# A change to a kernel

A Trainium2 kernel in raw Bass. Each change is traced through the code before it is run; then its result is given, and at the end why.

## The inputs

From the reference program:

~~~python
kernel_name = 'mk_gnn_resnorm_d2_gnn_r8_94ab34'
~~~

The reference program's inputs, by name, type and shape:

~~~text
x: float32 [6250, 128]
src: int32 [100000]
dst: int32 [100000]
edge_type_32: int32 [100000]
edge_weight1: float32 [100000, 1]
L0_gnn_weight: float32 [8, 128, 128]
L0_gnn_w_comp: float32 [32, 8]
L0_gnn_loop_weight: float32 [128, 128]
L0_gnn_h_bias: float32 [128]
L1_gnn_theta_w: float32 [128, 128]
L1_gnn_phi_w: float32 [128, 128]
L1_gnn_fc1_w: float32 [128, 128]
L1_gnn_bn0_g: float32 [128]
L1_gnn_bn0_b: float32 [128]
L1_gnn_bn1_g: float32 [128]
L1_gnn_bn1_b: float32 [128]
~~~

## The kernel

This version passes the check below. Parts that the changes do not touch are left out, as marked.

~~~python
from contextlib import ExitStack
import concourse.bass as bass
from concourse import mybir
P = 128
F32 = mybir.dt.float32
BF16 = mybir.dt.bfloat16
I32 = mybir.dt.int32
ALU = mybir.AluOpType
ACT = mybir.ActivationFunctionType
AX = mybir.AxisListType
EPS = 1e-5
D = 128
TILE = 128
TPC = 4
CHUNK = TILE * TPC
CPG = 4
TPG = TPC * CPG
TPP = TPG // 2
GROUP = CHUNK * CPG
TNODES = 128
TNODES_BITS = 7
WIN = 80
TWIN = 24
WPB = 4
TPR = 8
ROW = TPR * TILE
SPAN = 1 << 13
def take(eng, sem, n=1):
    eng.wait_ge(sem, n)
    eng.sem_inc(sem, -n)
# ... lines 31 to 37 left out
def gnn_kernel(nc, x, src, dst, etype, norm, weight, w_comp, loop_w, h_bias,
# ... lines 39 to 41 left out
    R, B = w_comp.shape
    NW = (N + TNODES - 1) // TNODES
    NXW = (N + WIN - 1) // WIN
    NTW = (N + TWIN - 1) // TWIN
    LASTN = N - (NW - 1) * TNODES
    NBU = (NW + WPB - 1) // WPB
    NWP = NBU * WPB
    NG = (E + GROUP - 1) // GROUP
    NCH = NG * CPG
    NT = NG * TPG
    NR = NT // TPR
# ... lines 53 to 57 left out
    ZW = B * TWIN
    EVEN, ODD = NG - NG // 2, NG // 2
    assert NG % 2 == 1 and NBU % 2 == 1 and NW % 2 == 1
    assert 0 < LASTC <= CHUNK and NR * TPR == NT and FULLR == NR - 1 == WHOLE + 1 and LEDGE and NW > (NBU - 1) * WPB
    assert TPC * TPR == 2 * TPG and NC == NG // 2 + 1 and NR == (NC - 1) * TPC + 2
# ... lines 63 to 68 left out
    with ctx:
        atab = nc.dram_tensor("atab", [(NW + 1) * TNODES, 3 * D], BF16, kind="Internal").ap()
        btab = nc.dram_tensor("btab", [(NW + 1) * TNODES, D], F32, kind="Internal").ap()
        digits_d = nc.dram_tensor("digits_d", [2, NT * TILE], BF16, kind="Internal").ap()
        bounds_d = nc.dram_tensor("bounds_d", [NR, TPR // TPC], I32, kind="Internal").ap()
        firsts_d = nc.dram_tensor("firsts_d", [NR, TPR], I32, kind="Internal").ap()
        reaches_d = nc.dram_tensor("reaches_d", [NR, TPR], I32, kind="Internal").ap()
# ... lines 76 to 78 left out
        ACC = sb("ACC", [P, NWP * TNODES])
        iota_w = sb("iota_w", [P, TNODES])
# ... lines 81 to 91 left out
        normT = sb("normT", [P, NC * TPC * TPR])
# ... lines 93 to 102 left out
        G = sb("G", [P, 2, TPG, D])
# ... lines 104 to 106 left out
        oh_lo = sb("oh_lo", [P, 2, TPC, TNODES], BF16)
        oh_hi = sb("oh_hi", [P, 2, TPC, NW], BF16)
        small = sb("small", [P, 64])
        theta_s = sb("theta_s", [P, D])
        phi_s = sb("phi_s", [P, D])
        fc1_s = sb("fc1_s", [P, D])
        thph = sb("thph", [P, 2 * D])
        center = sb("center", [P, D])
        ctab = sb("ctab", [P, 3 * D])
        ssq = sb("ssq", [P, NWP])
        fc1T = sb("fc1T", [P, D])
        fc1sT = sb("fc1sT", [P, D])
        shift_row = sb("shift_row", [P, D])
        floor_row = sb("floor_row", [P, D])
        diag = sb("diag", [P, D])
        diag_t = sb("diag_t", [P, D])
        loop_s = sb("loop_s", [P, D])
        bn_in = sb("bn_in", [P, 5])
        stats = sb("stats", [P, 2 * CPG, 6])
        moments = sb("moments", [P, NG // 2 + 2 * CPG, 3])
        pair_mv = sb("pair_mv", [P, 2])
        ln_st = sb("ln_st", [P, NWP, 3])
        ln_mv = sb("ln_mv", [P, NWP, 2])
        ln_r = sb("ln_r", [P, NWP])
        rcnt = sb("rcnt", [P, NWP])
        cnt = sb("cnt", [P, NWP])
        cnt1 = sb("cnt1", [P, NWP])
        ln_b = sb("ln_b", [P, NWP])
        xn = sb("xn", [P, 2, WPB * D])
# ... lines 136 to 142 stand in the diff
            at[0] += n
            assert at[0] <= BIG_N
            return BIG[:, at[0] - n:at[0]]
        stage = part(2 * GROUP).rearrange("p (s n) -> p s n", s=2)
        R2 = part(CPG * CHUNK).rearrange("p (s q d) -> p s q d", s=CPG, q=TPC)
        oh3 = part(GROUP)
        digits = oh3[0:2, :].bitcast(BF16).rearrange("p (s n) -> p s n", s=2)
        oh3 = oh3[:, 0:CPG * TPC * WIN].rearrange("p (s q n) -> p s q n", s=CPG, q=TPC)
        ast = part(WPB * 3 * D).bitcast(BF16).rearrange("p (s w a d) -> p s w a d", s=2, w=WPB, a=3)
        aw = part(CPG * 3 * D // 2).bitcast(BF16).rearrange("p (s a d) -> p s a d", s=CPG, a=3)
        awx = part(3 * D // 2).bitcast(BF16).rearrange("p (a d) -> p a d", a=3)
        at[0] = 2 * GROUP + CPG * CHUNK + GROUP
        XS = part(NWP * D).rearrange("p (w d) -> p w d", d=D)
        XC = part(WPB * D).rearrange("p (w d) -> p w d", d=D)
        square = R2[:, 0:3, :, :]
        hot = G[:, :, :, :].rearrange("p s t d -> p s (t d)")
# ... lines 159 to 165 stand in the diff
        basis = part(B * D).rearrange("p (k f) -> p k f", k=B)
        rel_oh = part(ROW // 2).bitcast(BF16)
        wbd = part(TPC * B)
        wbd_r = part(TPC * B)
        wbd_p = part(3 * TPC * B // 2).bitcast(BF16).rearrange("p (a n) -> p a n", a=3)
        p_int = part(2).bitcast(I32)
        xf, accf = flat(X[:, :, :]), ACC[:, :]
        XT = xf
        def rows(of, k, dt=F32):
            v = of[0:NR, ROW * k:ROW * (k + 1)]
            return (v if dt is F32 else v.bitcast(dt)).rearrange("p (b e) -> p b e", b=TPR)
        r_src, r_dst = (rows(xf, k, I32) for k in range(2))
        r_nrm, f_src, f_rel0, f_rel = (rows(xf, k) for k in range(2, 6))
        f_hi, f_lo, f_dst, f_min = (rows(accf, k) for k in range(4))
        i_rel, i_hi = (rows(accf, k, I32) for k in range(4, 6))
        a_hi = i_hi
        dig_hi, dig_lo = (bst[0:NR, k, :].bitcast(BF16).rearrange("p (b e) -> p b e", b=TPR) for k in range(2))
        t_min, t_max, t_first, t_reach, t_ext = (part(TPR)[0:NR, :] for _ in range(5))
        t_int = part(2 * TPR)[0:NR, :].bitcast(I32)
        e_reach = part(TPR)[0:NR, :].bitcast(I32)
        e_wide = part(1)[0:NR, :].bitcast(I32)
        e_first = part(TPR)[0:NR, :].bitcast(I32)
        CPR = TPR // TPC
        c_min, c_max, c_base = (part(CPR)[0:NR, :] for _ in range(3))
        c_ext = part(2 * CPR)[0:NR, :].bitcast(I32)
        c_win = part(CPR)[0:NR, :].bitcast(I32)
        PS = ctx.enter_context(nc.psum_tensor("PS", [P, 8, 512], F32))
        steps0 = PS[:, 6, 2 * P:2 * P + TWIN]
        steps_lo, steps_hi = PS[:, 6, 0:TNODES], PS[:, 6, TNODES:TNODES + NW]
# ... lines 195 to 228 left out
        loop_ps = sem("loop_ps")
        loop_done = sem("loop_done")
        x_gathered = [sem(f"x_gathered{i}") for i in range(2 * CPG)]
        soh_ready = sem("soh_ready")
        soh_free = sem("soh_free")
        z_ready = sem("z_ready")
        z_copied = sem("z_copied")
# ... lines 236 to 240 left out
        seg_ready = sem("seg_ready")
        seg_free = sem("seg_free")
        ohx_ready = sem("ohx_ready")
        segx_ready = sem("segx_ready")
        added = sem("added")
# ... lines 246 to 330 left out
        def in_batch(b):
            return slice(WPB * CUT[b], min(WPB * CUT[b + 1], NW))
        def store_unit(eng, u):
            full = min(len(real_windows(u)), NW - 1 - WPB * u)
            if full:
                eng.dma_start(out[u * WPB * TNODES:(u * WPB + full) * TNODES, :].rearrange("(w p) d -> p w d", p=P),
                              X[:, u * WPB:u * WPB + full, :]).then_inc(res_out, 16)
            if full < len(real_windows(u)):
                eng.dma_start(out[(NW - 1) * TNODES:N, :], X[0:LASTN, NW - 1, :]).then_inc(res_out, 16)
        def unit(t, u):
            return t[:, WPB * u:WPB * u + len(real_windows(u)), :]
        def windows_of(u):
            return range(NW - WPB * u + 1 if last(u, NBU) else WPB)
        def first_use(use):
            return isinstance(use, int) and use == 0
        def last(i, n):
            return isinstance(i, int) and i == n - 1
        def after(g, h, use, k):
            if k + 1 < CPG:
                return g, h, use, k + 1
            if last(g, NG):
# ... lines 352 to 357 left out
        def reaches_of(eng, c, n):
            return nc.values_load_multi_w_load_instructions(
                bounds[0:1, bass.ds(c, n)], engines=[eng.engine], min_val=SPAN, max_val=SPAN * (NXW + 1) - 1,
                skip_runtime_bounds_check_because="it is a count and a node")[1]
        def firsts_of(eng, t, n):
            return nc.values_load_multi_w_load_instructions(
                firsts[0:1, bass.ds(t, n)], engines=[eng.engine], min_val=0, max_val=N - 1,
                skip_runtime_bounds_check_because="it is a node")[1]
# ... lines 366 to 372 left out
        def tile_windows(eng, g, body, before):
            with eng.If(eng.value_load(wide[0:1, bass.ds(g, 1)], min_val=0, max_val=NTW) >= 1):
                before()
                with eng.Fori(0, TPG) as j:
                    reach = eng.value_load(reaches[0:1, bass.ds(TPG * g + j, 1)], min_val=SPAN, max_val=SPAN * (NTW + 1) - 1)
                    body(j, reach)
        def least_dst(eng, reach):
            return nc.s_assert_within(reach % SPAN, 0, N - 1, skip_runtime_bounds_check_because="it is a node")
# ... lines 381 to 388 left out
        def _(sp):
# ... lines 390 to 402 left out
            for q in range(TPC):
                sp.dma_start(wbd[q * R:(q + 1) * R, q * B:(q + 1) * B], w_comp).then_inc(wcomp_in, 16)
            sp.dma_start(basis, weight.rearrange("b d f -> d b f")).then_inc(wts_in, 16)
            for a, t in ((loop_s, loop_w), (theta_s, theta), (phi_s, phi), (fc1_s, fc1)):
# ... lines 407 to 419 left out
            for k, dg in enumerate((dig_hi, dig_lo)):
                sp.dma_start(digits_d[k, :].rearrange("(p b e) -> p b e", p=NR, e=TILE), dg).then_inc(rows_out, 16)
            sp.wait_ge(rows_out, 16 * 6)
            def first_pass(g, h, use):
                take(sp, xw_free)
                if last(g, NG):
                    sp.dma_start(xn[0:LASTN, h, 0:D], x[(NW - 1) * TNODES:N, :]).then_inc(x_in[h], 16)
                else:
                    sp.dma_start(xn[:, h, 0:D], x[bass.ds(g * TNODES, TNODES), :]).then_inc(x_in[h], 16)
                    if h == 0:
                        take(sp, typ_free)
                        if last(use + 1, NC):
# ... lines 432 to 443 left out
            def store_b(u, s, use):
                n = len(windows_of(u))
                take(sp, bst_ready)
                sp.dma_start(btab[bass.ds(u * (WPB * TNODES), n * TNODES), :].rearrange("(w p) d -> p w d", p=P),
                             bst[:, s, 0:n * D].rearrange("p (w d) -> p w d", w=n)).then_inc(bst_out[s], 16)
            by_pairs(sp, NBU, store_b)
            def store_a(u, s, use):
                n = len(windows_of(u))
                take(sp, ast_ready)
                sp.dma_start(atab[bass.ds(u * (WPB * TNODES), n * TNODES), :].rearrange("(w p) n -> p w n", p=P),
# ... lines 454 to 460 left out
            def load_windows(wide_chunks):
                def one(g, h, use):
                    for k in range(CPG):
                        if k == CPG // 2 and not last(g, NG):
# ... lines 465 to 481 left out
            def load_halves(i, h, use):
                if isinstance(i, int) and i < 2:
                    return
                for n in range(2):
                    c = slice(n * GROUP // 2, (n + 1) * GROUP // 2)
                    take(sp, half_free)
                    sp.dma_start(stage[:, h, c], spill[bass.ds(NG - 1 - i, 1), :, c].rearrange("o p n -> (o p) n")).then_inc(half_in[h][n], 16)
            def load_e(i, h, use):
                if isinstance(i, int) and i < 2:
# ... lines 491 to 504 left out
        def _(pool):
# ... lines 506 to 511 left out
            for t, step, n, cm in ((iota_w, 1, TNODES, 0), (win_off, WIN, NXW + 1, 0), (win_off0, TWIN, NTW + 1, 0), (node_col, WIN, NXW + 1, 1), (iota_h, 1, NW, 0)):
# ... lines 513 to 516 left out
            def gather_x():
                for g in range(NG):
                    for k in range(CPG):
                        take(pool, g_free)
                        for q in range(TPC):
                            t = TPC * k + q
                            nc.gpsimd.indirect_dma_start(
                                out=G[:, g % 2, t, :], out_offset=None, in_=x,
                                in_offset=bass.IndirectOffsetOnAxis(ap=srcT[:, TPG * g + t:TPG * g + t + 1], axis=0),
# ... lines 526 to 530 left out
            for g in range(NG):
                for k in range(CPG):
                    take(pool, g_free)
                    for q in range(TPC):
                        t = TPC * k + q
                        nc.gpsimd.indirect_dma_start(
                            out=G[:, g % 2, t, :], out_offset=None, in_=btab[:, :],
                            in_offset=bass.IndirectOffsetOnAxis(ap=srcT[:, TPG * g + t:TPG * g + t + 1], axis=0),
# ... lines 539 to 541 left out
            for w in range(NW):
                nc.gpsimd.tensor_scalar(XS[:, w, :], shift_row[:, :], cnt[:, w:w + 1], None, ALU.mult).then_inc(shift_ready, 1)
                nc.gpsimd.tensor_scalar(XC[:, w % WPB, :], X[:, w, :], cnt1[:, w:w + 1], None, ALU.mult).then_inc(scaled_x, 1)
                if w % WPB == WPB - 1 or w == NW - 1:
# ... lines 546 to 548 left out
                    nc.gpsimd.tensor_tensor(unit(XS, u), unit(XS, u), XC[:, 0:len(real_windows(u)), :], ALU.add).then_inc(xs_ready, 1)
# ... lines 550 to 554 left out
                    ins = nc.gpsimd.tensor_scalar(X[:, v, :], X[:, v, :], ln_st[:, v, 1:2], ln_r[:, v:v + 1], ALU.subtract, ALU.mult)
                ins.then_inc(res_ready["pool"], 1)
        @block.tensor
        def _(pe):
            pe.wait_ge(const_done, 9)
            arrays = iter(range(6))
            def to_columns(f):
                k = next(arrays)
                if k >= 3:
                    pe.wait_ge(cols_ready, k - 2)
                for b in range(TPR):
                    mm = pe.transpose(PS[:, 2 + 2 * (k % 3) + b // 4, (b % 4) * NR:(b % 4 + 1) * NR], f[:, b, :], ident[0:NR, 0:NR])
                mm.then_inc(rows_T, 1)
            pe.wait_ge(src_rows, 1)
            to_columns(f_src)
            pe.wait_ge(rel0_rows, 1)
            to_columns(f_rel0)
            pe.wait_ge(edges_in["norm"], 48)
            to_columns(r_nrm)
            for f, ready in ((f_rel, rel_rows), (f_hi, hi_rows), (f_lo, lo_rows)):
                pe.wait_ge(ready, 1)
                to_columns(f)
            pe.wait_ge(wts_in, 16 * 10)
            pe.wait_ge(cols_ready, 6)
            for k, a in enumerate((theta_s, phi_s, fc1_s)):
                mm = pe.transpose(PS[:, 6, k * D:(k + 1) * D], a[:, :], ident[:, :])
            mm.then_inc(wT_ps, 1)
            pe.wait_ge(coef_consts, 1)
            def look_up_coef():
# ... lines 584 to 612 stand in the diff
                def one(g, h, use):
                    def whole_group():
                        for k in range(CPG):
                            reached(pe, "pe", x_gathered[CPG * h + k], 16 * TPC * (use + 1))
                        pe.sem_inc(group_in, 1)
                    def tile(j, reach):
                        def further(i):
                            take(pe, ohx_ready)
                            pe.matmul(PS[:, 6, 0:ZW], gx, sohx.rearrange("p k n -> p (k n)"), start=True, stop=True).then_inc(zx_ready, 1)
                            take(pe, zx_copied)
                            for b in range(B):
                                mm = pe.matmul(PS[:, 6, ZW:ZW + TWIN], basis[:, b, :], zsx[:, b, :], start=(b == 0), stop=(b == B - 1))
                            mm.then_inc(segx_ready, 1)
                        further_windows(pe, reach, further)
                    if wide_tiles:
# ... lines 628 to 644 stand in the diff
                if u >= CPG:
                    take(pe, bank_free)
                pe.matmul(PS[:, u % CPG, 0:n * D], ident[:, :], flat(unit(XS, u)), start=True, stop=False, skip_group_check=True)
            def turn_sums(u):
                n = len(real_windows(u))
                for w in real_windows(u):
                    v = WPB * u + w
                    mm = pe.matmul(PS[:, u % CPG, w * D:(w + 1) * D], ACC[:, v * TNODES:(v + 1) * TNODES], ident[:, :],
                                   start=False, stop=(w == n - 1), skip_group_check=True)
                mm.then_inc(sums_turned, 1)
            def centred(u, s, use):
                take(pe, xres_ready)
                take(pe, cb_free, 2)
                for w in windows_of(u):
                    for half in range(2):
                        mm = pe.matmul(PS[:, 2 * (u % 3) + half, w * D:(w + 1) * D], ACC[:, bass.ds((u * WPB + w) * TNODES, TNODES)],
                                       ctab[:, half * D:(half + 1) * D], start=True, stop=True, skip_group_check=True)
                mm.then_inc(cb_ps, 1)
            for u in range(NBU):
                centred(u, u % 2, u // 2)
            def dst_tables(u, s, use):
                take(pe, a_free)
                for w in windows_of(u):
                    mm = pe.matmul(PS[:, 6 + s, w * D:(w + 1) * D], ACC[:, bass.ds((u * WPB + w) * TNODES, TNODES)],
                                   ctab[:, 2 * D:3 * D], start=True, stop=True, skip_group_check=True)
                mm.then_inc(a_ps, 1)
            for u in range(NBU):
                dst_tables(u, u % 2, u // 2)
# ... lines 673 to 679 left out
            def edge_features(wide_chunks):
                def one(g, h, use):
                    for k in range(CPG):
# ... lines 683 to 686 left out
                        for q in range(TPC):
                            pe.matmul(PS[:, 2 + k, q * TILE:(q + 1) * TILE], G[:, h, TPC * k + q, :], ident[:, :],
                                      start=(q == 0), stop=False, skip_group_check=True)
# ... lines 690 to 694 left out
                        for a in range(3):
                            mm = pe.matmul(PS[:, 2 + k, :], aw[0:WIN, k, a, :], ohT[0:WIN, k % 2, :],
                                           start=False, stop=(a == 2), skip_group_check=True)
                        mm.then_inc(look_first if wide_chunks else look_done, 1)
                        take(pe, cnt_oh)
                        for q in range(TPC):
                            mm = pe.matmul(PS[:, 7, 0:NW], oh_lo[:, k % 2, q, :], oh_hi[:, k % 2, q, :],
                                           start=(isinstance(g, int) and g == 0 and k == 0 and q == 0),
                                           stop=(last(g, NG) and k == CPG - 1 and q == TPC - 1), skip_group_check=True)
                        mm.then_inc(cnt_done, 1)
                        def further(i):
                            take(pe, awx_in, 16)
                            take(pe, ohTx_ready)
                            for a in range(3):
                                mm = pe.matmul(PS[:, 2 + k, :], awx[0:WIN, a, :], ohTx[0:WIN, :],
                                               start=False, stop=(a == 2), skip_group_check=True)
                            mm.then_inc(lookx_done, 1)
# ... lines 712 to 717 left out
            def second_product(i, h, use):
                first = isinstance(i, int) and i == 0
                for k in range(CPG):
                    if first or k % 2 == 0:
# ... lines 722 to 730 left out
            def second_again(g, h, use, k):
                held = isinstance(g, int) and g < 2
# ... lines 733 to 736 left out
                for q in range(TPC):
                    t = TPC * k + q
                    mm = pe.matmul(PS[:, k, q * D:(q + 1) * D], hot[:, h, t * TILE:(t + 1) * TILE], fc1sT[:, :],
                                   start=True, stop=True)
                mm.then_inc(y_ready, 1)
            def sum_edges(wide_chunks):
                def one(g, h, use):
                    for k in range(CPG):
# ... lines 745 to 750 left out
                        for q in range(TPC):
                            mm = pe.matmul(PS[:, 4 + k, 0:WIN], R2[:, k, q, :], oh3[:, k, q, :],
                                           start=(q == 0), stop=(q == TPC - 1))
                        mm.then_inc(seg_ready, 1)
                        def further(i):
                            take(pe, ohx_ready)
                            for q in range(TPC):
                                mm = pe.matmul(PS[:, 4 + k, P:P + WIN], R2[:, k, q, :], ohx[:, q, :],
                                               start=(q == 0), stop=(q == TPC - 1))
                            mm.then_inc(segx_ready, 1)
                        if wide_chunks:
                            further_windows(pe, reach_of(pe, CPG * g + k), further)
                by_pairs(pe, NG, one)
            second_again(0, 0, 0, 0)
            second_again(0, 0, 0, 1)
            second_again(0, 0, 0, 2)
            by_width(pe, widest_chunk(pe), sum_edges)
            pe.wait_ge(xs_ready, NBU)
            for u in range(CPG):
                preset_bank(u)
            pe.wait_ge(sums_done, 1)
            for u in range(NBU):
                if u >= CPG:
                    preset_bank(u)
                turn_sums(u)
        @block.scalar
        def _(act):
            act.wait_ge(const_done, 9)
            act.activation(small[:, 60:61], ones[:, 0:1], ACT.Sqrt)
            act.wait_ge(edges_in["src"], 48)
            act.activation(f_src, r_src, ACT.Copy).then_inc(src_rows, 1)
            def columns(k, to):
                act.wait_ge(rows_T, k + 1)
                at_b = 2 + 2 * (k % 3)
                act.activation(to[:, 0:NT].rearrange("p (r a b) -> p a b r", a=2, b=TPR // 2), PS[:, at_b:at_b + 2, 0:TPR // 2 * NR].rearrange("p a (b r) -> p a b r", r=NR), ACT.Copy).then_inc(cols_ready, 1)
            columns(0, srcT)
            for k, to in enumerate((dst0T, normT, dstT, hiT, loT)):
                columns(k + 1, to)
            act.wait_ge(rows_used, 1)
            act.activation(ACC[:, :], ones[:, 0:1].to_broadcast([P, NWP * TNODES]), ACT.Copy, scale=0.0).then_inc(acc_zero, 1)
# ... lines 791 to 802 stand in the diff
                        act.sem_inc(xw_free, 1)
                        act.activation(XT[:, bass.ds(g * TNODES, TNODES)], PS[:, 7, 0:P], ACT.Copy).then_inc(xwT_ready, 1)
            by_pairs(act, NG, copy_z)
            def squares(u, s):
                take(act, cb_ps)
                for w in windows_of(u):
                    v = u * WPB + w
                    ins = act.activation(square[:, u % 3, w, :], PS[:, 2 * (u % 3), w * D:(w + 1) * D], ACT.Square,
                                         accum_out=ssq[:, bass.ds(v, 1)])
                ins.then_inc(squares_ready, 1)
            def src_tables(u, s, use):
                if not last(u, NBU):
                    squares(u + 1, 1 - s)
                n = len(windows_of(u))
                at_u = bass.ds(u * WPB, n)
                take(act, var_ready)
                act.activation(ln_mv[:, at_u, 1], ln_mv[:, at_u, 0], ACT.Sqrt).then_inc(sd_ready, 1)
                take(act, r_ready)
                if not first_use(use):
                    reached(act, "act", bst_out[s], 16 * use)
                for w in range(n):
                    ins = act.activation(bst[:, s, w * D:(w + 1) * D], PS[:, 2 * (u % 3) + 1, w * D:(w + 1) * D], ACT.Copy, scale=ln_r[:, bass.ds(u * WPB + w, 1)])
                ins.then_inc(act_self, 1)
                take(act, act_self)
                act.sem_inc(cb_free, 1)
                act.sem_inc(bst_ready, 1)
            squares(0, 0)
            for u in range(NBU):
# ... lines 831 to 861 left out
            def deviation(at):
                take(act, bn_var)
                act.activation(small[:, at + 3:at + 4], small[:, at + 2:at + 3], ACT.Sqrt).then_inc(bn_sd, 1)
            deviation(0)
            act.wait_ge(bn0_ready, 1)
            def relu_e(i, h, use):
                first = isinstance(i, int) and i == 0
                for n in range(2):
# ... lines 870 to 872 left out
                    c = slice(n * GROUP // 2, (n + 1) * GROUP // 2)
                    if first:
                        c = slice(n * GROUP // 2, n * GROUP // 2 + CHUNK)
                        act.activation(hot[:, h, c], stage[:, h, c], ACT.Relu, bias=small[:, 6:7],
                                       scale=small[:, 5:6]).then_inc(hot_ready, 1)
                        c = slice(n * GROUP // 2 + CHUNK, (n + 1) * GROUP // 2)
# ... lines 879 to 886 left out
            def relu_e_again(g, h, use):
# ... lines 888 to 891 left out
                for k in range(CPG):
                    c = slice(k * CHUNK, (k + 1) * CHUNK)
# ... lines 894 to 925 left out
        def _(dve):
# ... lines 927 to 935 left out
            step(dve.scalar_tensor_tensor(out=rel_col[:, :], in0=p_int[:, 1:2], scalar=-float(R), in1=p_int[:, 0:1],
                                          op0=ALU.mult, op1=ALU.add))
# ... lines 938 to 940 left out
            step(dve.tensor_tensor(f_min, f_min, f_dst, ALU.add))
# ... lines 942 to 944 left out
            step(dve.tensor_tensor(f_rel0, f_dst, each(t_first, TILE), ALU.subtract))
# ... lines 946 to 952 left out
            assert TWIN == 8 * 3 and N <= 8 * 1023
            step(dve.tensor_tensor(t_ext, t_max, t_first, ALU.subtract))
            step(dve.tensor_scalar(t_int[:, 0:TPR], t_ext, 0.0, None, ALU.max))
            step(dve.tensor_scalar(t_int[:, TPR:2 * TPR], t_int[:, 0:TPR], 3, None, ALU.arith_shift_right))
            step(dve.tensor_scalar(t_int[:, 0:TPR], t_int[:, TPR:2 * TPR], 683.0, None, ALU.mult))
            step(dve.tensor_scalar(t_int[:, TPR:2 * TPR], t_int[:, 0:TPR], 11, None, ALU.arith_shift_right))
            step(dve.tensor_copy(t_ext, t_int[:, TPR:2 * TPR]))
            dve.tensor_reduce(e_wide, t_ext, AX.X, ALU.max)
            dve.tensor_copy(e_first, t_first)
            step(dve.tensor_scalar(t_reach, t_first, float(SPAN), None, ALU.add))
            step(dve.scalar_tensor_tensor(out=e_reach, in0=t_ext, scalar=float(SPAN), in1=t_reach, op0=ALU.mult, op1=ALU.add))
# ... lines 964 to 970 left out
            step(dve.tensor_scalar(c_base, c_min, float(SPAN), None, ALU.add))
            step(dve.scalar_tensor_tensor(out=c_win, in0=c_ext[:, CPR:2 * CPR], scalar=float(SPAN), in1=c_base,
                                          op0=ALU.mult, op1=ALU.add))
# ... lines 974 to 976 left out
            step(dve.tensor_scalar(dig_hi, i_hi, float(TNODES), None, ALU.mult))
            step(dve.scalar_tensor_tensor(out=dig_lo, in0=i_hi, scalar=-float(TNODES), in1=i_rel, op0=ALU.mult, op1=ALU.add))
            dve.sem_inc(setup_out, 1)
            step(dve.tensor_scalar(a_hi, r_dst, TNODES_BITS, None, ALU.arith_shift_right))
            step(dve.tensor_copy(f_hi, a_hi))
            dve.sem_inc(hi_rows, 1)
            step(dve.scalar_tensor_tensor(out=f_lo, in0=f_hi, scalar=-float(TNODES), in1=f_dst, op0=ALU.mult, op1=ALU.add))
            dve.sem_inc(lo_rows, 1)
            dve.wait_ge(wcomp_in, 16 * TPC)
            for a in range(3):
                step(dve.tensor_copy(wbd_p[:, a, :], wbd if a == 0 else wbd_r))
                if a < 2:
                    step(dve.tensor_tensor(wbd_r, wbd if a == 0 else wbd_r, wbd_p[:, a, :], ALU.subtract))
            dve.sem_inc(coef_consts, 1)
            dve.wait_ge(wT_ps, 1)
            step(dve.tensor_copy(thph[:, 0:D], PS[:, 6, 0:D]))
            step(dve.tensor_copy(fc1T[:, :], PS[:, 6, 2 * D:3 * D]))
            step(dve.tensor_tensor(thph[:, D:2 * D], PS[:, 6, D:2 * D], thph[:, 0:D], ALU.subtract))
            dve.wait_ge(cols_ready, 6)
            step(dve.memset(normT[:, NT:], 0.0))
            step(dve.memset(X[:, NW - 1:NWP, :], 0.0))
            dve.sem_inc(rows_used, 1)
            dve.sem_inc(wT_done, 1)
            step(dve.tensor_copy(steps0, iota_w[:, 0:TWIN]))
            step(dve.memset(moments[:, 0:NG // 2, 0], float(2 * GROUP)))
            def one_hot_types():
                take(dve, typ_in, 16 * TPC)
                step(dve.tensor_scalar(rel_oh, typ_i, rel_col[:, :], None, ALU.is_equal))
                dve.sem_inc(typ_free, 1)
                dve.sem_inc(rel_oh_ready, 1)
            def scale_coef(c):
# ... lines 1008 to 1014 stand in the diff
            scale_coef(0)
            dve.wait_ge(bnd_in, 64)
            step(dve.tensor_reduce(widest_c[:, :], bounds[:, :], AX.X, ALU.max))
            step(dve.tensor_scalar(widest_c[:, :], widest_c[:, :], SPAN.bit_length() - 1, None, ALU.arith_shift_right))
            step(dve.tensor_scalar(widest_c[:, :], widest_c[:, :], 1.0, None, ALU.subtract))
            dve.sem_inc(widest_c_known, 1)
            dve.tensor_reduce(widest[:, :], wide_r[:, :], AX.X, ALU.max)
            step(dve.tensor_reduce(wide[:, :].rearrange("o (g n) -> o g n", n=1), wide_r[:, :].rearrange("o (g n) -> o g n", g=NG), AX.X, ALU.max))
            dve.sem_inc(wide_ready, 1)
            coefs = coef.rearrange("p t k -> p (t k)")
            def scaled_hot(g, p, j):
                t = TPG * g + TPP * p + j
                ins = dve.scalar_tensor_tensor(out=soh[:, p, j, :, :], in0=over(steps0, B, TWIN),
                                               scalar=dst0T[:, bass.ds(t, 1)], in1=each(coefs[:, bass.ds(t * B, B)], TWIN),
# ... lines 1029 to 1038 stand in the diff
                        t = TPG * g + j
                        def further(i):
                            take(dve, added)
                            step(dve.tensor_copy(gx, G[:, h, bass.ds(j, 1), :].rearrange("p o d -> p (o d)")))
                            step(dve.tensor_scalar(ohx[:, 0, 0:TWIN], iota_w[:, 0:TWIN], win_off0[:, bass.ds(i, 1)],
                                                   dst0T[:, bass.ds(t, 1)], ALU.add, ALU.is_equal))
                            step(dve.tensor_tensor(sohx, over(ohx[:, 0, 0:TWIN], B, TWIN), each(coefs[:, bass.ds(t * B, B)], TWIN), ALU.mult))
                            dve.sem_inc(ohx_ready, 1)
                            take(dve, zx_ready)
                            step(dve.tensor_copy(zsx.rearrange("p k n -> p (k n)"), PS[:, 6, 0:ZW]))
                            dve.sem_inc(zx_copied, 1)
                            take(dve, segx_ready)
                            accx = ACC[:, bass.ds(nc.s_assert_within(reach % SPAN + i * TWIN, 0, N - 1, skip_runtime_bounds_check_because="no window starts past the greatest dst"), TWIN)]
                            step(dve.tensor_tensor(accx, accx, PS[:, 6, ZW:ZW + TWIN], ALU.add))
                            dve.sem_inc(added, 1)
# ... lines 1054 to 1077 stand in the diff
                def one(g, h, use):
                    if wide_tiles:
                        tile_windows(dve, g, tile(g, h), lambda: take(dve, group_in))
                    half(g, h, use, 0)
                    half(g, h, use, 1)
                    acc = ACC[:, bass.ds(g * TNODES, TNODES)]
                    take(dve, loop_ps)
                    take(dve, added)
                    dve.scalar_tensor_tensor(out=acc, in0=PS[:, 7, P:2 * P], scalar=bn_in[:, 4:5], in1=acc,
# ... lines 1087 to 1098 stand in the diff
                step(dve.drain())
            take(dve, cw_ps)
            dve.tensor_copy(ctab[:, 0:D], center[:, :])
            dve.tensor_copy(ctab[:, D:2 * D], PS[:, 5, D:2 * D])
            step(dve.tensor_copy(ctab[:, 2 * D:3 * D], PS[:, 5, 0:D]))
            dve.sem_inc(seg_free, 2)
            dve.sem_inc(loop_done, 1)
            take(dve, acc_zero)
# ... lines 1107 to 1113 stand in the diff
            def residual0(u):
                cols = bass.ds(u * (WPB * TNODES), len(windows_of(u)) * TNODES)
                dve.scalar_tensor_tensor(out=ACC[:, cols], in0=ACC[:, cols], scalar=0.0, in1=XT[:, cols],
                                         op0=ALU.max, op1=ALU.add).then_inc(xres_ready, 1)
            def normalise0(u, s, use):
                n = len(windows_of(u))
                at_u = bass.ds(u * WPB, n)
                take(dve, squares_ready)
                step(dve.tensor_scalar(ln_mv[:, at_u, 0], ssq[:, at_u], 1.0 / D, EPS, ALU.mult, ALU.add))
                dve.sem_inc(var_ready, 1)
                if u + 3 < NBU:
                    residual0(u + 3)
                take(dve, sd_ready)
                step(dve.reciprocal(ln_r[:, at_u], ln_mv[:, at_u, 1]))
                dve.sem_inc(r_ready, 1)
                for w in range(n):
                    v = u * WPB + w
                    ins = dve.tensor_scalar(win(X, v), PS[:, 2 * (u % 3), w * D:(w + 1) * D], ln_r[:, bass.ds(v, 1)], None, ALU.mult)
                ins.then_inc(cb_free, 1)
            for u in range(3):
                residual0(u)
            for u in range(NBU):
                normalise0(u, u % 2, u // 2)
            def split_a(u, s, use):
                n = len(windows_of(u))
                take(dve, as_ready)
                if not first_use(use):
                    reached(dve, "dve", ast_out[s], 16 * use)
# ... lines 1142 to 1153 left out
            def count_hots(g, k):
                tiles = bass.ds(TPG * g + TPC * k, TPC)
                take(dve, cnt_done)
                dve.tensor_tensor(oh_lo[:, k % 2, :, :], over(steps_lo, TPC, TNODES), each(loT[:, tiles], TNODES), ALU.is_equal)
                dve.tensor_tensor(oh_hi[:, k % 2, :, :], over(steps_hi, TPC, NW), each(hiT[:, tiles], NW),
# ... lines 1159 to 1166 left out
            def chunk_stats(i, h, k):
                if last(i, NG):
# ... lines 1169 to 1172 left out
            def keep_pair(i, h, use):
                if h == 0 and not first_use(use):
                    take(dve, pair_known)
                    ins = dve.tensor_copy(moments[:, bass.ds(use - 1, 1), 1:3].rearrange("p o n -> p (o n)"), pair_mv[:, :])
                    if last(i, NG):
# ... lines 1178 to 1180 left out
            def first_moments(g, h, use, k):
# ... lines 1182 to 1184 left out
                cols = LASTC if last(g, NG) and k == CPG - 1 else CHUNK
                dve.bn_stats(chunk_stats(g, h, k), stage[:, h, k * CHUNK:k * CHUNK + cols])
            def edge_features(wide_chunks):
                def one(g, h, use):
# ... lines 1189 to 1205 left out
                    if last(g, NG):
# ... lines 1207 to 1216 left out
            def deviation(at, g):
                dve.drain()
                step(dve.bn_aggr(small[:, at + 1:at + 3], flat(moments[:, :, :])))
                step(dve.tensor_scalar(small[:, at + 2:at + 3], small[:, at + 2:at + 3], EPS, None, ALU.add))
                dve.sem_inc(bn_var, 1)
                step(dve.scalar_tensor_tensor(out=small[:, at + 7:at + 8], in0=small[:, at + 1:at + 2], scalar=-1.0,
                                              in1=bn_in[:, g:g + 1], op0=ALU.mult, op1=ALU.mult))
            def scale_and_shift(at, g, b):
                take(dve, bn_sd)
                step(dve.reciprocal(small[:, at + 4:at + 5], small[:, at + 3:at + 4]))
                dve.tensor_tensor(small[:, at + 5:at + 6], small[:, at + 4:at + 5], bn_in[:, g:g + 1], ALU.mult).then_inc(dve_self, 1)
                dve.scalar_tensor_tensor(out=small[:, at + 6:at + 7], in0=small[:, at + 7:at + 8], scalar=small[:, at + 4:at + 5],
                                         in1=bn_in[:, b:b + 1], op0=ALU.mult, op1=ALU.add).then_inc(dve_self, 1)
# ... lines 1230 to 1238 left out
            def second_moments(i, h, use):
                for k in range(CPG):
# ... lines 1241 to 1245 left out
                    if last(i, NG) and k == CPG - 1:
                        pairs_to_sums()
                    cols = LASTC if isinstance(i, int) and i == 0 and k == CPG - 1 else CHUNK
# ... lines 1249 to 1256 left out
            def edge_hots(g, k):
                tiles = bass.ds(TPG * g + TPC * k, TPC)
                dve.tensor_tensor(oh3[:, k % CPG, :, :], over(iota_w[:, 0:WIN], TPC, WIN), each(dstT[:, tiles], WIN), ALU.is_equal)
# ... lines 1260 to 1276 left out
            def add_sums(k, base):
                take(dve, seg_ready)
                take(dve, added)
                acc = ACC[:, bass.ds(base, WIN)]
                dve.tensor_tensor(acc, acc, PS[:, 4 + k, 0:WIN], ALU.add).then_inc(added, 1)
            def add_further(g, k, reach, base):
                def further(i):
                    for q in range(TPC):
                        t = TPG * g + TPC * k + q
                        step(dve.tensor_scalar(ohx[:, q, :], iota_w[:, 0:WIN], win_off[:, bass.ds(i, 1)],
                                               dstT[:, bass.ds(t, 1)], ALU.add, ALU.is_equal))
# ... lines 1288 to 1290 left out
                    take(dve, added)
                    dve.tensor_tensor(accx, accx, PS[:, 4 + k % CPG, P:P + WIN], ALU.add).then_inc(added, 1)
                further_windows(dve, reach, further)
            def sum_edges(wide_chunks):
                def one(g, h, use):
                    first = isinstance(g, int) and g == 0
                    if not wide_chunks:
                        reaches_g = [None, None, *reaches_of(dve, 0, 2)] if first else reaches_of(dve, CPG * g - 2, CPG)
                    for k in range(CPG):
                        if not (first and k < 2):
# ... lines 1301 to 1305 left out
                        if not (last(g, NG) and k == CPG - 1):
                            shifted((k + 1) % CPG)
                        if not (last(g, NG) and k >= CPG - 2):
# ... lines 1309 to 1316 left out
            dve.sem_inc(added, 1)
            shifted(0)
            by_width(dve, widest_chunk(dve), sum_edges)
            take(dve, added)
            dve.sem_inc(sums_done, 1)
            def add_x(u):
# ... lines 1323 to 1325 left out
                dve.tensor_tensor(unit(X, u), xT[:, u % 2, 0:n * D].rearrange("p (w d) -> p w d", w=n), unit(X, u),
                                  ALU.add).then_inc(x_added, 1)
# ... lines 1328 to 1333 left out
            def variances(b):
                dve.drain()
                step(dve.tensor_scalar(ln_mv[:, in_batch(b), 0], ln_st[:, in_batch(b), 2], 1.0 / D, EPS, ALU.mult, ALU.add))
# ... lines 1337 to 1376 left out
~~~

## The check

Each version is built for the chip and then run in the instruction-level simulator with its race detector on. The run must end, and the outputs must be finite and agree with the reference within bounds. A version can fail by a data race, a semaphore race, a deadlock, NaN or inf, wrong values, a read of memory that it has not written, or a refusal by the build. The simulator fills memory that was never written with NaN and refuses most reads of bytes that still belong to an earlier tile.

## Change 1, to the kernel above

~~~diff
--- before.py
+++ after.py
@@ -136,7 +136,7 @@
         xT = sb("xT", [P, 2, WPB * D])
         bst = sb("bst", [P, 2, WPB * D])
         resid = sb("resid", [P, WPB * D])
-        BIG_N = 15 * 1024
+        BIG_N = 18 * 1024
         BIG = sb("BIG", [P, BIG_N])
         at = [0]
         def part(n):
@@ -159,7 +159,7 @@
         at[0] = 0
         coef = part(NC * TPC * TPR * B).rearrange("p (t k) -> p t k", k=B)
         soh = part(2 * TPP * ZW).rearrange("p (s t k n) -> p s t k n", s=2, t=TPP, k=B)
-        zs = part(2 * TPP * ZW).rearrange("p (s t k n) -> p s t k n", s=2, t=TPP, k=B)
+        zs = part(2 * TPG * ZW).rearrange("p (s t k n) -> p s t k n", s=2, t=TPG, k=B)
         sohx = part(ZW).rearrange("p (k n) -> p k n", k=B)
         zsx = part(ZW).rearrange("p (k n) -> p k n", k=B)
         gx = part(D)
@@ -584,29 +584,31 @@
                 take(pe, rel_oh_ready)
                 for b in range(TPR):
                     for a in range(3):
-                        mm = pe.matmul(PS[:, 4, 2 * P + b * TPC * B:2 * P + (b + 1) * TPC * B], rel_oh[:, b * TILE:(b + 1) * TILE],
+                        mm = pe.matmul(PS[:, 7, 2 * P + b * TPC * B:2 * P + (b + 1) * TPC * B], rel_oh[:, b * TILE:(b + 1) * TILE],
                                        wbd_p[:, a, :], start=(a == 0), stop=(a == 2), skip_group_check=True)
                 return mm
             pe.wait_ge(wT_done, 1)
             look_up_coef().then_inc(coef_ps, 1)
             pe.matmul(PS[:, 5, 0:2 * D], center[:, :], thph[:, :], start=True, stop=True).then_inc(cw_ps, 1)
             pe.wait_ge(wide_ready, 1)
-            def scaled_sums(h, use, p):
-                take(pe, soh_ready)
-                for c in range(2):
+            def scaled_sums(h, use, p, chunks=(0, 1), copied=True):
+                if 0 in chunks:
+                    take(pe, soh_ready)
+                for c in chunks:
                     k = 2 * p + c
                     reached(pe, "pe", x_gathered[CPG * h + k], 16 * TPC * (use + 1))
-                    take(pe, z_copied)
+                    if copied:
+                        take(pe, z_copied)
                     for q in range(TPC):
                         mm = pe.matmul(PS[:, 2 * c + q // 2, (q % 2) * ZW:(q % 2 + 1) * ZW], G[:, h, TPC * k + q, :],
                                        soh[:, p, TPC * c + q, :, :].rearrange("p k n -> p (k n)"), start=True, stop=True)
                     mm.then_inc(z_ready, 1)
-            def basis_product(p, coef_too):
+            def basis_product(h, half=None):
+                tiles = slice(0, TPG) if half is None else slice(TPP * half, TPP * (half + 1))
+                bank = 4 + (1 - h if half == 1 else h)
                 take(pe, seg_free)
-                if coef_too:
-                    look_up_coef()
                 for b in range(B):
-                    mm = pe.matmul(PS[:, 4 + p, 0:TPP * TWIN], basis[:, b, :], zs[:, p, :, b, :],
+                    mm = pe.matmul(PS[:, bank, tiles.start * TWIN:tiles.stop * TWIN], basis[:, b, :], zs[:, h, tiles, b, :],
                                    start=(b == 0), stop=(b == B - 1), skip_group_check=True)
                 mm.then_inc(seg_ready, 1)
             def add_messages(wide_tiles):
@@ -628,17 +630,25 @@
                         tile_windows(pe, g, tile, whole_group)
                     scaled_sums(h, use, 0)
                     if not (isinstance(g, int) and g == 0):
-                        basis_product(1, False)
+                        basis_product(1 - h)
                     reached(pe, "pe", x_in[h], 16 * (use + 1))
                     take(pe, loop_done)
                     pe.transpose(PS[:, 7, 0:P], xn[:, h, 0:D], ident[:, :]).then_inc(xwT_ps, 1)
-                    scaled_sums(h, use, 1)
-                    basis_product(0, h == 0 and not last(g, NG))
+                    if last(g, NG):
+                        scaled_sums(h, use, 1, (0,))
+                        take(pe, z_copied)
+                        basis_product(h, 0)
+                    else:
+                        scaled_sums(h, use, 1)
                     take(pe, xwT_ready)
-                    pe.matmul(PS[:, 7, P:2 * P], loop_s[:, :], XT[:, bass.ds(g * TNODES, TNODES)], start=True, stop=True).then_inc(loop_ps, 1)
+                    mm = pe.matmul(PS[:, 7, P:2 * P], loop_s[:, :], XT[:, bass.ds(g * TNODES, TNODES)], start=True, stop=True, skip_group_check=True)
+                    if h == 0 and not last(g, NG):
+                        mm = look_up_coef()
+                    mm.then_inc(loop_ps, 1)
                 by_pairs(pe, NG, one)
+                scaled_sums((NG - 1) % 2, NG // 2, 1, (1,), copied=False)
                 take(pe, z_copied, 2)
-                basis_product(1, False)
+                basis_product((NG - 1) % 2, 1)
             by_width(pe, widest_tile(pe), add_messages)
             def preset_bank(u):
                 n = len(real_windows(u))
@@ -791,12 +801,12 @@
             act.sem_inc(z_copied, 2)
             def copy_z(g, h, use):
                 for k in range(CPG):
-                    p, c = k // 2, k % 2
+                    c = k % 2
                     take(act, z_ready)
                     act.sem_inc(g_free, 1)
                     if c == 1:
                         act.sem_inc(soh_free, 1)
-                    act.activation(zs[:, p, TPC * c:TPC * (c + 1), :, :].rearrange("p (a q) k n -> p a (q k n)", a=2),
+                    act.activation(zs[:, h, TPC * k:TPC * (k + 1), :, :].rearrange("p (a q) k n -> p a (q k n)", a=2),
                                    PS[:, 2 * c:2 * c + 2, 0:2 * ZW], ACT.Copy).then_inc(z_copied, 1)
                     if k == 2:
                         take(act, xwT_ps)
@@ -1008,7 +1018,7 @@
                 tiles = bass.ds(c * TPC * TPR, TPC * TPR)
                 nrm = normT[:, tiles].rearrange("p (q b o) -> p q b o", q=TPC, o=1).to_broadcast([P, TPC, TPR, B])
                 step(dve.tensor_tensor(coef[:, tiles, :].rearrange("p (q b) k -> p q b k", q=TPC),
-                                       PS[:, 4, 2 * P:2 * P + TPC * TPR * B].rearrange("p (b q k) -> p q b k", b=TPR, q=TPC),
+                                       PS[:, 7, 2 * P:2 * P + TPC * TPR * B].rearrange("p (b q k) -> p q b k", b=TPR, q=TPC),
                                        nrm, ALU.mult))
             one_hot_types()
             take(dve, coef_ps)
@@ -1029,10 +1039,10 @@
                                                op0=ALU.is_equal, op1=ALU.mult)
                 if j == TPP - 1:
                     ins.then_inc(soh_ready, 1)
-            def add_tile(at, p, t):
+            def add_tile(at, bank, t):
                 acc = ACC[:, bass.ds(at, TWIN)]
                 take(dve, added)
-                dve.tensor_tensor(acc, acc, PS[:, 4 + p, t * TWIN:(t + 1) * TWIN], ALU.add).then_inc(added, 1)
+                dve.tensor_tensor(acc, acc, PS[:, bank, t * TWIN:(t + 1) * TWIN], ALU.add).then_inc(added, 1)
             def add_messages(wide_tiles):
                 def tile(g, h):
                     def one(j, reach):
@@ -1054,24 +1064,22 @@
                         further_windows(dve, reach, further)
                     return one
                 def half(g, h, use, p):
-                    first = isinstance(g, int) and g == 0 and p == 0
-                    before = TPG * g - TPP if p == 0 else TPG * g
+                    first = isinstance(g, int) and g == 0
                     more = not last(g, NG)
                     if more and h == 0 and p == 0:
                         one_hot_types()
                     if not first:
-                        starts = firsts_of(dve, before, TPP)
-                        take(dve, seg_ready)
-                        if more and h == 0 and p == 1:
-                            scale_coef(use + 1)
+                        starts = firsts_of(dve, TPG * g - TPG + TPP * p, TPP)
+                        if p == 0:
+                            take(dve, seg_ready)
                     if more:
                         take(dve, soh_free)
                     for j in range(TPP):
                         if not first:
-                            add_tile(starts[j], 1 - p, j)
+                            add_tile(starts[j], 4 + 1 - h, TPP * p + j)
                         if more:
                             scaled_hot(g + 1, p, j)
-                    if not first:
+                    if not first and p == 1:
                         take(dve, added)
                         dve.sem_inc(added, 1)
                         dve.sem_inc(seg_free, 1)
@@ -1087,12 +1095,15 @@
                                              op0=ALU.add, op1=ALU.add).then_inc(added, 1)
                     take(dve, added)
                     dve.sem_inc(added, 1)
+                    if h == 0 and not last(g, NG):
+                        scale_coef(use + 1)
                     dve.sem_inc(loop_done, 1)
                 by_pairs(dve, NG, one)
-                starts = firsts_of(dve, TPG * NG - TPP, TPP)
-                take(dve, seg_ready)
-                for t in range(TPP):
-                    add_tile(starts[t], 1, t)
+                for p in range(2):
+                    starts = firsts_of(dve, TPG * (NG - 1) + TPP * p, TPP)
+                    take(dve, seg_ready)
+                    for j in range(TPP):
+                        add_tile(starts[j], 4 + (NG - 1 + p) % 2, TPP * p + j)
             for p in range(2):
                 for j in range(TPP):
                     scaled_hot(0, p, j)
@@ -1107,7 +1118,6 @@
             dve.sem_inc(added, 1)
             by_width(dve, widest_tile(dve), add_messages)
             take(dve, added)
-            take(dve, seg_free)
             dve.sem_inc(cb_free, 6)
             dve.sem_inc(a_free, 2)
             dve.sem_inc(as_free, 2)
~~~

### Trace

1. Hunks in order.
 - `BIG_N` 15·1024 → 18·1024 words.
 - `zs` gets `TPG` tiles per slot; its slot index becomes h.
 - PE: `look_up_coef` moves from bank 4 to bank 7, columns 256 on. `scaled_sums` gains `chunks` and `copied`. `basis_product` covers a whole group, or a half for the last group, in bank 4/5. The loop product and coefficient lookup share `loop_ps`.
 - ACT: `copy_z` writes `zs[:, h, 4k:4k+4]`.
 - DVE: `scale_coef` reads bank 7 and is moved behind the loop add. `half` and `add_tile` get new banks and indices, with one `seg_ready` and one `seg_free` per group. There is a new tail of adds.
 - The final `take(dve, seg_free)` is removed.

2. Space inside BIG. `zs` grows by 2·8·ZW = 16·24·B words. The old lookup had to fit columns 256 to 256+32B of a bank, so B ≤ 8 and the growth is at most 3072 words. BIG grows by exactly 3072, so `assert at[0] <= BIG_N` holds as before. The later names in this layout (`basis`, `rel_oh`, `wbd`) shift together and stay disjoint. Total SBUF grows by 12 KiB. Several allocations and N are left out, so the total cannot be formed. The visible large pieces (BIG 72 KiB, G 16 KiB, X and ACC of NWP·512 bytes each) leave room under 208 KiB for moderate N; a small risk remains.

3. Shapes. The product has 16·24 = 384 fp32 columns, under the 512 of one bank. The moving operand `zs[:, h, tiles, b, :]` is SBUF fp32 with two free dims. Lookup columns 256 to at most 512 of bank 7 do not touch 0:128 (transpose) or 128:256 (loop). Each is legal.

4. Is `zs` fully written before `basis_product(1 - h)`? `z_copied` starts at 2, so the n-th take proves n−2 copies. At g=1, k=0 and k=1 are takes 5 and 6, proving 4 copies: all of group 0. The product reads `zs[:, 0]`, tiles 0..15, into bank 4. At g=2 take 10 proves 8 copies: group 1, slot 1, bank 5. No stale read arises.

5. Can ACT overwrite slot 0 while PE reads it? Group 2's first copy needs `z_ready` from group 2's k=0 matmuls, issued after group 0's product in iteration 1. The Trainium skill's TensorE page says matmuls complete in program order, so that increment proves the product finished reading.

6. `seg_free` by hand. It starts at 2. Iteration 1 takes for bank 4, iteration 2 for bank 5, and iteration 3 needs one release, given in `half(1, p=1)` after all 16 tiles of group 0 have been added and `take(dve, added)` has passed. Bank 4 is then rewritten safely. DVE's bank is `4 + 1 - h`: g=1 gives 4, g=2 gives 5. `firsts_of` starts at 16g−16+8p, so g=1 reads tiles 0..7 then 8..15, matching columns `(TPP * p + j)*24`. The second half needs no fresh `seg_ready`, since one product covers both.

7. The last group, NG odd, so h=0. PE runs k=0, k=1, then `basis_product(1)` for group NG−2 in bank 5. `scaled_sums(h, use, 1, (0,))` runs k=2, and one extra `take(pe, z_copied)` makes 4NG takes, proving 4NG−2 copies: chunks 0 and 1 of this group. `basis_product(0, 0)` reads tiles 0..7 into bank 4, columns 0:192. Its `seg_free` is take NG and needs NG−2 releases, the last after group NG−3 is added, which was the previous content of bank 4. ACT's concurrent k=2 copy writes tiles 8..11, which are disjoint.

8. Does the delayed k=3 hang anything? ACT handles `xwT_ps` at k==2, before waiting for k=3, so `xwT_ready` arrives and PE issues the loop product. Then k=3 runs with `copied=False`; banks 2,3 were last read by the k=1 copy, proven by the extra take. Its `use` is NG//2, equal to the last group's. `take(pe, z_copied, 2)` brings takes to 4NG+2, all copies done and zero left. `basis_product(0, 1)` uses bank 5, columns 192:384, after take NG+1, needing NG−1 releases. The last comes from `half(NG-1, p=1)`, which needs only the product for NG−2, already issued.

9. DVE's tail: p=0 bank 4+(NG−1)%2 = 4, tiles 0..7; p=1 bank 5, tiles 8..15, each behind a `seg_ready`. Banks and columns agree with step 8. `seg_free` gets 2+(NG−1) increments and NG+1 takes, so it ends at 0. The removed take would now have nothing to consume.

10. Bank 7 at the start. `to_columns` with k=2 and 5 used it, but `cols_ready` ≥ 6 precedes `wT_done`. DVE's `scale_coef(0)` is stepped before `wide_ready`, on which PE waits before any transpose into bank 7. No collision arises there.

11. Bank 7 in the loop. PE takes `loop_done`, transposes; ACT copies 0:128 and raises `xwT_ready`; PE writes loop and coefficients; the last lookup matmul raises `loop_ps`; DVE reads both, then raises `loop_done`. Access is strictly alternating. The lookup's `start=True` clears bits over the whole bank, which the Trainium skill's PSUM page says clears no data; the loop sum is one finished matmul and its 128:256 data survives. Each coefficient group of three matmuls runs unbroken, so no open sum is lost.

12. Could the lookup wait forever, or `coef` come late? `rel_oh_ready` is raised by `one_hot_types()` at the start of `half(g, 0, ., 0)`, before DVE waits on `loop_ps`, and `typ_in` depends on SP's x and types loads, not on this lookup. `scale_coef(use + 1)` fills groups 2use+2 and 2use+3 at the end of g=2use. Their first use is `scaled_hot(g + 1)` in iteration 2use+1. The `rel_oh` overwrite at g+2 follows the taken `loop_ps`. The last group skips on both engines under the same condition.

13. Wide tiles. PE's `further` at g needs DVE's `tile(g)`, reached after iteration g−1. That needs group g−2's product and `loop_ps` of g−1, both issued earlier by PE. G slot h is not freed until group g's z products run, after the wide loop. No cycle is formed. The definitions of `by_pairs` and `reached` are left out.

14. Weighing: counts balance at first, middle and last trips, and no race or wrong bank was found. The riskiest new access is DVE's coefficient read in bank 7 beside PE's and ACT's use of it, closed by `take(pe, loop_done)` before the transpose. The residual doubt is unseen SBUF space. The forecast is a pass.

Verdict before the run: it passes the check (chance of passing: 86 in 100).

### Result

The version passed the check. It also gave the right result on a Trainium2 chip.

## Why change 1 passed

A near version failed with a data race:

~~~text
PsumBankConflict: PSUM bank conflict (core 0): DVE READ(PS) and the earlier PE WRITE(PS) both use PSUM bank 4, partitions 0-31, and nothing orders them: the earlier instruction is PE instruction #1934 and engine DVE is only synchronized with PE instructions through #1922.
Prior Instruction I-8649 :  PE Matmult out=[dt.float32@PS_set+2240:[[4096, 128], [1, 192]]] in=[dt.float32@BIG_set+11176:[[18432, 128], [192, 8], [1, 24]], dt.float32@BIG_set+17024:[[18432, 128], [1, 128]]] start_tensor_calc=False stop_tensor_calc=True tile_size=(128, 128) tile_position=(0, 0)  update:S[seg_ready]++1
[cut]
~~~

From that version to this one:

~~~diff
--- before.py
+++ after.py
@@ -606,8 +606,8 @@
             def basis_product(h, half=None):
                 tiles = slice(0, TPG) if half is None else slice(TPP * half, TPP * (half + 1))
-                if half != 1:
-                    take(pe, seg_free)
+                bank = 4 + (1 - h if half == 1 else h)
+                take(pe, seg_free)
                 for b in range(B):
-                    mm = pe.matmul(PS[:, 4 + h, tiles.start * TWIN:tiles.stop * TWIN], basis[:, b, :], zs[:, h, tiles, b, :],
+                    mm = pe.matmul(PS[:, bank, tiles.start * TWIN:tiles.stop * TWIN], basis[:, b, :], zs[:, h, tiles, b, :],
                                    start=(b == 0), stop=(b == B - 1), skip_group_check=True)
                 mm.then_inc(seg_ready, 1)
@@ -1040,8 +1040,8 @@
                 if j == TPP - 1:
                     ins.then_inc(soh_ready, 1)
-            def add_tile(at, h, t):
+            def add_tile(at, bank, t):
                 acc = ACC[:, bass.ds(at, TWIN)]
                 take(dve, added)
-                dve.tensor_tensor(acc, acc, PS[:, 4 + h, t * TWIN:(t + 1) * TWIN], ALU.add).then_inc(added, 1)
+                dve.tensor_tensor(acc, acc, PS[:, bank, t * TWIN:(t + 1) * TWIN], ALU.add).then_inc(added, 1)
             def add_messages(wide_tiles):
                 def tile(g, h):
@@ -1077,5 +1077,5 @@
                     for j in range(TPP):
                         if not first:
-                            add_tile(starts[j], 1 - h, TPP * p + j)
+                            add_tile(starts[j], 4 + 1 - h, TPP * p + j)
                         if more:
                             scaled_hot(g + 1, p, j)
@@ -1104,5 +1104,5 @@
                     take(dve, seg_ready)
                     for j in range(TPP):
-                        add_tile(starts[j], (NG - 1) % 2, TPP * p + j)
+                        add_tile(starts[j], 4 + (NG - 1 + p) % 2, TPP * p + j)
             for p in range(2):
                 for j in range(TPP):
@@ -1119,5 +1119,4 @@
             by_width(dve, widest_tile(dve), add_messages)
             take(dve, added)
-            take(dve, seg_free)
             dve.sem_inc(cb_free, 6)
             dve.sem_inc(a_free, 2)
~~~

The tightest place is the split last product. NG is odd, so h is 0. `basis_product(h, 0)` writes bank 4, columns 0:192, and its `seg_ready` starts DVE's tail adds. PE meanwhile issues the k=3 sums and `basis_product((NG - 1) % 2, 1)`. DVE's reads of the first half and PE's write of the second are not ordered with each other.

The near version wrote `PS[:, 4 + h, ...]` in both halves and skipped `take(pe, seg_free)` for half 1. The message shows that write at `PS_set+2240`, which is 4·512 + 192: bank 4, columns 192:384. The columns are disjoint, but the Trainium skill's PSUM page sets the rule by bank and quadrant, not by address. The checker reported exactly that.

Here `bank = 4 + (1 - h if half == 1 else h)` sends half 1 to bank 5, and DVE reads it through `4 + (NG - 1 + p) % 2`. Bank 5 held group NG−2. The added `take(pe, seg_free)` is take NG+1 on a count that starts at 2, so it needs NG−1 releases, the last given once DVE has added group NG−2. The increments total 2 + (NG−1) = NG+1, which PE now consumes entirely. That is why `take(dve, seg_free)` had to go; keeping it would likely leave DVE waiting (not run).

The trace in hindsight. The forecast was right. Steps 7 to 9 decided it: half 0 in bank 4, half 1 in bank 5, take NG+1 needing NG−1 releases, and a final count of 0. The trace did not name the near fault, DVE reading half 0 while PE writes half 1. It established the separate banks but ranked the bank 7 coefficient read as riskiest. Step 2 left total SBUF space open, and the successful build settles it. Steps 12 and 13 rested partly on left-out lines (the type loads, `by_pairs`, `reached`); the pass shows no hang for the tested inputs.

To carry over. When one PSUM product is split so that a reader starts on the first half, check that the second half waits for that reader or goes to another bank whose last reader is awaited, since disjoint columns do not separate them. Then recount the free semaphore to its final value, including any closing take on another engine.
